# A change to a kernel

A Trainium2 kernel in Tile. Each change is traced through the code before it is run; then its result is given, and at the end why.

## The kernel

This version passes the check below. Lines that stand in the diff are not repeated here, as marked.

~~~python
from collections import defaultdict
from contextlib import ExitStack
import concourse.bass as bass
import concourse.tile as tile
from concourse import mybir
from concourse.masks import make_identity
from concourse._compat import with_exitstack
F32 = mybir.dt.float32
I32 = mybir.dt.int32
AF = mybir.ActivationFunctionType
ALU = mybir.AluOpType
AX = mybir.AxisListType
PSUM = bass.MemoryType.PSUM
DRAM = bass.MemoryType.DRAM
@with_exitstack
def kernel_body(
    ctx: ExitStack,
    tc: tile.TileContext,
    x: bass.AP,
    src: bass.AP,
    mask: bass.AP,
    wqT: bass.AP,
    bq: bass.AP,
    wkT: bass.AP,
    bk: bass.AP,
    wvT: bass.AP,
    bv: bass.AP,
    lut: bass.AP,
    gate_idxT: bass.AP,
    up_idxT: bass.AP,
    down_idxT: bass.AP,
    out: bass.AP,
):
    nc = tc.nc
    P = 128
    B, C, T = x.shape
    HEADS, D = 16, 16
    LUT = lut.shape[0]
    INTER = gate_idxT.shape[1]
    NEG = 1.0e6
    EPS = 1e-5
    QK = 0.25
    NCH = T // P
    NCC = C // P
    NK = B * NCC
# ... lines 46 to 63 stand in the diff
    nc.vector.memset(eps, EPS)
    lut_b = cpool.tile([P, LUT], F32, tag="lut", name="lut_b")
    lut_x = cpool.tile([P, LUT // 2], I32, tag="lutx", name="lut_x")
    wg = wpool.tile([P, NH, INTER], F32, tag="wg", name="wg")
    wu = wpool.tile([P, NH, INTER], F32, tag="wu", name="wu")
    x2_d = [dpool.tile([P, T], F32, tag=f"x2_{k}", name=f"x2_{k}") for k in range(NK)]
    def row_stats(pool, mv, xt, name):
        st = pool.tile([P, 6], F32, tag="bn", name=f"bn_{name}")
        nc.vector.bn_stats(st, xt)
        nc.vector.bn_aggr(mv, st)
    def row_rstd(mv, rstd, nmr):
        nc.scalar.activation(rstd, mv[:, :, 1], AF.Sqrt, bias=eps)
        nc.vector.reciprocal(rstd, rstd)
        nc.vector.scalar_tensor_tensor(nmr, mv[:, :, 0], -1.0, rstd, ALU.mult, ALU.mult)
    lut_i = lut_b.bitcast(I32)
    def look_up(pool, dst, it, name):
        rows, n = it.shape
        v = nc.vector
        def new(tag):
            return pool.tile([P, n], I32, tag=tag, name=f"{tag}_{name}")[:rows]
        m, ops = [], []
        def low():
            m.append(new("b0"))
            v.tensor_scalar(m[0], it, 31, 31, ALU.logical_shift_left, ALU.arith_shift_right)
        def bit(i):
            m.append(new(f"b{i}"))
            v.tensor_scalar(m[i], it, 1 << i, None, ALU.bitwise_and)
        ops.append(low)
        for i in range(1, 4):
            ops.append(lambda i=i: bit(i))
        d = dst.bitcast(I32)
        got = {}
        def leaf(k, to):
            a, c = lut_x[:rows, k : k + 1], lut_i[:rows, 2 * k : 2 * k + 1]
            v.tensor_scalar(to, m[0], a, c, ALU.bitwise_and, ALU.bitwise_xor)
            got[k] = to
        def join(level, k, k2):
            v.copy_predicated(got[k], m[level], got[k2])
        ops.append(lambda: leaf(0, d))
        ops.append(lambda: leaf(1, new("ta")))
        ops.append(lambda: join(1, 0, 1))
        ops.append(lambda: leaf(2, new("tb")))
        ops.append(lambda: leaf(3, new("ta")))
        ops.append(lambda: join(1, 2, 3))
        ops.append(lambda: join(2, 0, 2))
        ops.append(lambda: leaf(4, new("tb")))
        ops.append(lambda: leaf(5, new("ta")))
        ops.append(lambda: join(1, 4, 5))
        ops.append(lambda: leaf(6, new("tc")))
        ops.append(lambda: leaf(7, new("ta")))
        ops.append(lambda: join(1, 6, 7))
        ops.append(lambda: join(2, 4, 6))
        ops.append(lambda: join(3, 0, 4))
        return ops
    xTs = {}
    def load_x2(pool, n, t):
        xt = pool.tile([P, T], F32, tag="x2", name=f"x2_{n}_{t}", bufs=4)
        nc.sync.dma_start(xt, x2_d[4 * n + t])
        return xt
    def prep_stats(pool, n):
        mv = pool.tile([P, 4, 2], F32, tag="mv", name=f"mv_{n}")
        rstd = pool.tile([P, 4], F32, tag="rs", name=f"rs_{n}")
        nmr = pool.tile([P, 4], F32, tag="nr", name=f"nr_{n}")
        xts = [load_x2(pool, n, t) for t in range(4)]
        for t in range(4):
            row_stats(pool, mv[:, t, :], xts[t], f"f{n}_{t}")
        row_rstd(mv, rstd, nmr)
        xTs[n] = xpool.tile([P, NH, 4 * P], F32, tag="xT", name=f"xT_{n}")
        xns = {}
        def norm(t):
            xns[t] = pool.tile([P, T], F32, tag="xn2", name=f"xn2_{n}_{t}", bufs=2)
            nc.vector.tensor_scalar(
# ... lines 136 to 142 stand in the diff
                    pt[:, h * P : (h + 1) * P], xn[:, h * P : (h + 1) * P], ident
                )
            nc.scalar.copy(
                xTs[n][:, :, t * P : (t + 1) * P], pt.rearrange("p (h r) -> p h r", r=P)
            )
        return norm, turn
    with ExitStack() as att:
        ac = att.enter_context(tc.tile_pool(name="att_const", bufs=1))
        p1 = att.enter_context(tc.tile_pool(name="att1", bufs=1))
        p2 = att.enter_context(tc.tile_pool(name="att2", bufs=2))
        pp = att.enter_context(tc.tile_pool(name="att_p", bufs=3))
        lp = att.enter_context(tc.tile_pool(name="lookup", bufs=1))
# ... lines 155 to 168 stand in the diff
        nmr1 = ac.tile([P, NK], F32, tag="nmr1", name="nmr1")
# ... lines 170 to 195 stand in the diff
        def norm1(b, eng):
            xn = inp[b][1]
            for o in range(NCC):
                i = b * NCC + o
                eng.tensor_scalar(
# ... lines 201 to 589 stand in the diff
    ("ctx_2048", False),
    ("mask_Bx1x2048_fk1", False),
    ("L0_xattn_Wq", True),
    ("L0_xattn_bq", False),
    ("L0_xattn_Wk", True),
    ("L0_xattn_bk", False),
    ("L0_xattn_Wv", True),
    ("L0_xattn_bv", False),
    ("L0_ffn_lut", False),
    ("L0_ffn_gate_idx", True),
    ("L0_ffn_up_idx", True),
    ("L0_ffn_down_idx", True),
]
_OUTS = [((16, 256, 512), "float32")]
def kernel(**inputs):
    import numpy as _np
    import concourse.bacc as _bacc
    import concourse.tile as _tile
    from concourse import mybir as _mybir
    from concourse.bass_utils import run_bass_kernel_spmd as _run
    nc = _bacc.Bacc("TRN2", target_bir_lowering=False, num_devices=1)
    arrays, args = {}, []
    for name, turned in _INS:
        a = _np.asarray(inputs[name])
        a = _np.ascontiguousarray(a.T if turned else a)
        arrays[f"in_{name}_dram"] = a
        args.append(
            nc.dram_tensor(
                f"in_{name}_dram", a.shape, _mybir.dt.from_np(a.dtype), kind="ExternalInput"
            ).ap()
        )
    for i, (shape, dtype) in enumerate(_OUTS):
        dt = _mybir.dt.from_np(_np.dtype(dtype))
        args.append(nc.dram_tensor(f"out_{i}_dram", shape, dt, kind="ExternalOutput").ap())
    with _tile.TileContext(nc) as tc:
        kernel_body(tc, *args)
    r = _run(nc, [arrays], core_ids=[0])
    return r.results[0]["out_0_dram"]
~~~

## The check

Each version is built for the chip and then run in the instruction-level simulator with its race detector on. The run must end, and the outputs must be finite and agree with the reference within bounds. A version can fail by a data race, a semaphore race, a deadlock, NaN or inf, wrong values, a read of memory that it has not written, or a refusal by the build. The simulator fills memory that was never written with NaN and refuses most reads of bytes that still belong to an earlier tile. Tile gives a tile its slot at its first write; tiles of one tag take their slots in the order in which the code first writes them, while other ready work may be reordered; a deadlock over slots is found when the kernel is built.

## Change 1, to the kernel above

~~~diff
--- before.py
+++ after.py
@@ -46,18 +46,17 @@
     NU = 2 * NK
     NH = T // P
     NO = (INTER + P - 1) // P
-    AHEAD = 14
-    NSTEP = 8 * NU
+    AHEAD = 7
+    NSTEP = NCH * NU
     PIECE = INTER // 4
     ctx.enter_context(tc.manual_schedule())
     cpool = ctx.enter_context(tc.tile_pool(name="const", bufs=1))
     wpool = ctx.enter_context(tc.tile_pool(name="ffnw", bufs=1))
     rpool = ctx.enter_context(tc.tile_pool(name="res", bufs=2))
-    xpool = ctx.enter_context(tc.tile_pool(name="xT", bufs=2))
+    xpool = ctx.enter_context(tc.tile_pool(name="xT", bufs=3))
     dpool = ctx.enter_context(tc.tile_pool(name="dram", bufs=1, space=DRAM))
-    ps_sc = ctx.enter_context(tc.tile_pool(name="ps_sc", bufs=6, space=PSUM))
-    ps_pv = ctx.enter_context(tc.tile_pool(name="ps_pv", bufs=1, space=PSUM))
-    ps_m = ctx.enter_context(tc.tile_pool(name="ps_m", bufs=1, space=PSUM))
+    ps_a = ctx.enter_context(tc.tile_pool(name="ps_a", bufs=2, space=PSUM))
+    ps_b = ctx.enter_context(tc.tile_pool(name="ps_b", bufs=4, space=PSUM))
     ident = cpool.tile([P, P], F32, tag="ident", name="ident")
     make_identity(nc, ident)
     eps = cpool.tile([P, 1], F32, tag="eps", name="eps")
@@ -136,7 +135,7 @@
                 xns[t], xts[t], rstd[:, t : t + 1], nmr[:, t : t + 1], ALU.mult, ALU.add
             )
         def turn(t):
-            pt = ps_m.tile([P, 512], F32, tag="m", name=f"pt_{n}_{t}")
+            pt = ps_b.tile([P, 512], F32, tag="b", name=f"pt_{n}_{t}")
             xn = xns.pop(t)
             for h in range(NH):
                 nc.tensor.transpose(
@@ -155,14 +154,14 @@
         wq = ac.tile([P, NCC, C], F32, tag="wq", name="wq")
         wk = ac.tile([P, NCC, C], F32, tag="wk", name="wk")
         wv = ac.tile([P, NCC, C], F32, tag="wv", name="wv")
-        bqc = ac.tile([P, NCC], F32, tag="bqc", name="bqc")
-        bkc = ac.tile([P, NCC], F32, tag="bkc", name="bkc")
         bvb = ac.tile([P, C], F32, tag="bvb", name="bvb")
-        mrow = ac.tile([B * NCH, P], F32, tag="mrow", name="mrow")
-        mcol = ac.tile([P, B * NCH], F32, tag="mcol", name="mcol")
+        rows = ac.tile([B * NCH + 2 * NCC, P], F32, tag="rows", name="rows")
+        cols = ac.tile([P, B * NCH + 2 * NCC], F32, tag="cols", name="cols")
+        bqc = cols[:, B * NCH : B * NCH + NCC]
+        bkc = cols[:, B * NCH + NCC : B * NCH + 2 * NCC]
         mrows = ac.tile([P, T], F32, tag="mrows", name="mrows")
         mq16, mk16 = mrows[0:B], mrows[32 : 32 + B]
-        zeros, ones = mrows[64:65], mrows[96:97]
+        zeros, ones = mrows[64:80], mrows[96:104]
         mcomp = ac.tile([P, B, 32], F32, tag="mcomp", name="mcomp")
         mv1 = ac.tile([P, NK, 2], F32, tag="mv1", name="mv1")
         rstd1 = ac.tile([P, NK], F32, tag="rstd1", name="rstd1")
@@ -170,26 +169,24 @@
         qps = [ac.tile([P, T], F32, tag=f"qp{i}", name=f"qp{i}") for i in range(4)]
         kps = [ac.tile([P, T], F32, tag=f"kp{i}", name=f"kp{i}") for i in range(4)]
         vas = [ac.tile([P, NCH, HEADS, 32], F32, tag=f"va{i}", name=f"va{i}") for i in range(2)]
-        def four(row):
-            return row.rearrange("p (o t) -> p o t", o=1).to_broadcast([1, 4, T])
-        def x_of(b):
-            return x[b].rearrange("(o p) t -> p o t", p=P)
-        def load_xs(b):
-            xs = p2.tile([P, NCC, T], F32, tag="xs", name=f"xs_{b}", bufs=2)
-            nc.sync.dma_start(xs, x_of(b))
-            return xs
-        def stats1(b, xs):
+        qds = [dpool.tile([8, 32, T], F32, tag=f"qd{i}", name=f"qd{i}") for i in range(2)]
+        kds = [dpool.tile([8, 32, T], F32, tag=f"kd{i}", name=f"kd{i}") for i in range(2)]
+        def eight(row):
+            return row.rearrange("p (o t) -> p o t", o=1).to_broadcast([1, 8, T])
+        def stats1(b):
             for o in range(NCC):
-                row_stats(p2, mv1[:, b * NCC + o, :], xs[:, o, :], f"a{b}_{o}")
+                xs = rpool.tile([P, T], F32, tag="x2", name=f"xs_{b}_{o}", bufs=4)
+                nc.sync.dma_start(xs, x[b, o * P : (o + 1) * P, :])
+                row_stats(p2, mv1[:, b * NCC + o, :], xs, f"a{b}_{o}")
         def rstd1_of(lo, hi):
             at = slice(lo * NCC, hi * NCC)
             row_rstd(mv1[:, at, :], rstd1[:, at], nmr1[:, at])
         inp = {}
         def load_b(b):
+            xn = p2.tile([P, NCC, T], F32, tag="xn", name=f"xn_{b}")
+            nc.sync.dma_start(xn, x[b].rearrange("(o p) t -> p o t", p=P))
             cx = p2.tile([P, NCC, T], F32, tag="ctx", name=f"ctx_{b}")
             nc.sync.dma_start(cx, src[b].rearrange("(o p) t -> p o t", p=P))
-            xn = p2.tile([P, NCC, T], F32, tag="xn", name=f"xn_{b}")
-            nc.sync.dma_start(xn, x_of(b))
             mb = p2.tile([P, T], F32, tag="mb", name=f"mb_{b}")
             nc.sync.dma_start(mb, mask[b, 0].partition_broadcast(P))
             inp[b] = (cx, xn, mb)
@@ -201,389 +198,376 @@
                     xn[:, o, :], xn[:, o, :], rstd1[:, i : i + 1], nmr1[:, i : i + 1],
                     ALU.mult, ALU.add,
                 )
+        nc.gpsimd.memset(zeros, 0.0)
+        nc.gpsimd.memset(ones, 1.0)
+        nc.gpsimd.dma_start(
+            rows[0 : B * NCH], mask.rearrange("b o (c p) -> (b o c) p", p=P)
+        )
+        for i, w in enumerate((bq, bk)):
+            at = B * NCH + NCC * i
+            nc.gpsimd.dma_start(rows[at : at + NCC], w.rearrange("(o p) -> o p", p=P))
+        nc.gpsimd.dma_start(mq16, mask[:, 0, :])
+        nc.gpsimd.dma_start(mk16, mask[:, 0, :])
         load_b(0)
-        nc.scalar.dma_start(wk, wkT.rearrange("(o p) n -> p o n", p=P))
-        nc.scalar.dma_start(wq, wqT.rearrange("(o p) n -> p o n", p=P))
-        nc.scalar.dma_start(bqc, bq.rearrange("(o p) -> p o", p=P))
-        nc.scalar.dma_start(bkc, bk.rearrange("(o p) -> p o", p=P))
-        nc.scalar.dma_start(mq16, mask[:, 0, :])
-        nc.scalar.dma_start(mk16, mask[:, 0, :])
-        nc.scalar.dma_start(mrow, mask.rearrange("b o (c p) -> (b o c) p", p=P))
-        nc.scalar.dma_start(wv, wvT.rearrange("(o p) n -> p o n", p=P))
-        nc.scalar.dma_start(bvb, bv.partition_broadcast(P))
-        nc.scalar.dma_start(lut_b, lut.partition_broadcast(P))
+        nc.sync.dma_start(wk, wkT.rearrange("(o p) n -> p o n", p=P))
+        nc.sync.dma_start(wq, wqT.rearrange("(o p) n -> p o n", p=P))
+        for i in range(2):
+            for d in (qds[i], kds[i]):
+                nc.sync.dma_start(
+                    d[:, 16:32, :].rearrange("h r t -> r h t"),
+                    zeros.rearrange("r (o t) -> r o t", o=1).to_broadcast([16, 8, T]),
+                )
+            nc.sync.dma_start(kds[i][:, 17, :], ones)
+        nc.sync.dma_start(wv, wvT.rearrange("(o p) n -> p o n", p=P))
+        nc.sync.dma_start(bvb, bv.partition_broadcast(P))
+        nc.sync.dma_start(lut_b, lut.partition_broadcast(P))
+        for t in vas:
+            nc.gpsimd.memset(t, 1.0)
         for h in range(8):
             nc.gpsimd.dma_start(
                 mcomp[16 * h : 16 * (h + 1)], mask[:, 0, :].rearrange("b (a f) -> a b f", f=32)
             )
-        nc.gpsimd.memset(zeros, 0.0)
-        nc.gpsimd.memset(ones, 1.0)
-        for t in kps + qps:
-            nc.gpsimd.memset(t, 0.0)
-        for t in kps:
-            nc.gpsimd.dma_start(t[17 : P : 32, :], four(ones))
-        for t in vas:
-            nc.gpsimd.memset(t, 1.0)
-        stats1(0, inp[0][1])
+        for o in range(NCC):
+            row_stats(p2, mv1[:, o, :], inp[0][1][:, o, :], f"a0_{o}")
         rstd1_of(0, 1)
         norm1(0, nc.vector)
-        nc.vector.tensor_scalar(bqc, bqc, QK, None, ALU.mult)
         nc.vector.tensor_scalar(mq16, mq16, NEG, None, ALU.mult)
         nc.vector.tensor_scalar(mk16, mk16, -1.0, None, ALU.add)
-        even, odd = lut_i.rearrange("p (k two) -> p two k", two=2)[:, 0], lut_i.rearrange(
-            "p (k two) -> p two k", two=2
-        )[:, 1]
-        nc.vector.tensor_tensor(lut_x, even, odd, ALU.bitwise_xor)
-        pm = ps_m.tile([P, 512], F32, tag="m", name="pmcol")
-        nc.tensor.transpose(pm[:, : B * NCH], mrow, ident[: B * NCH, : B * NCH])
-        nc.scalar.copy(mcol, pm[:, : B * NCH])
-        nat, mbank = {}, {}
-        def project(k, which, o):
+        pc = ps_b.tile([P, 512], F32, tag="b", name="pcols")
+        n = B * NCH + 2 * NCC
+        nc.tensor.transpose(pc[:, :n], rows, ident[:n, :n])
+        nc.vector.tensor_copy(cols, pc[:, :n])
+        nc.vector.tensor_scalar(bqc, bqc, QK, None, ALU.mult)
+        def lut_diff():
+            pairs = lut_i.rearrange("p (k two) -> p two k", two=2)
+            nc.vector.tensor_tensor(lut_x, pairs[:, 0], pairs[:, 1], ALU.bitwise_xor)
+        nat = {}
+        def project(k, which):
             b, oc = divmod(k, NCC)
             cx, xn, mb = inp[b]
             w, src_t = (wk, cx) if which == "k" else (wq, xn)
-            if o == 0:
-                mbank[0] = ps_m.tile([P, 512], F32, tag="m", name=f"p{which}_{k}")
-            nc.tensor.matmul(
-                mbank[0], w[:, o, oc * P : (oc + 1) * P], src_t[:, o, :],
-                start=(o == 0), stop=(o == NCC - 1),
-            )
-            if o == NCC - 1:
-                t = p1.tile([P, T], F32, tag=f"nat{which}", name=f"nat{which}_{k}")
-                if which == "k":
-                    nc.scalar.activation(t, mbank[0], AF.Identity, bias=bkc[:, oc : oc + 1])
-                else:
-                    nc.scalar.activation(
-                        t, mbank[0], AF.Identity, bias=bqc[:, oc : oc + 1], scale=QK
-                    )
-                nc.gpsimd.tensor_tensor(t, t, mb, ALU.mult)
-                nat[which, k] = t
-        def spread(k, e):
+            ps = ps_b.tile([P, 512], F32, tag="b", name=f"p{which}_{k}")
+            for o in range(NCC):
+                nc.tensor.matmul(
+                    ps, w[:, o, oc * P : (oc + 1) * P], src_t[:, o, :],
+                    start=(o == 0), stop=(o == NCC - 1),
+                )
+            t = p1.tile([P, T], F32, tag=f"nat{which}", name=f"nat{which}_{k}")
+            if which == "k":
+                nc.scalar.activation(t, ps, AF.Identity, bias=bkc[:, oc : oc + 1])
+            else:
+                nc.scalar.activation(t, ps, AF.Identity, bias=bqc[:, oc : oc + 1], scale=QK)
+            nc.gpsimd.tensor_tensor(t, t, mb, ALU.mult)
+            nat[which, k] = t
+        def send(k, which):
+            b = k // NCC
+            d, m16 = (kds, mk16) if which == "k" else (qds, mq16)
+            nc.sync.dma_start(d[k % 2][:, 16, :], eight(m16[b : b + 1]))
+            nc.sync.dma_start(d[k % 2][:, 0:16, :], nat.pop((which, k)))
+        def fetch(k, e):
             i = 2 * (k % 2) + e
-            b = k // NCC
-            for which, tiles, m16 in (("k", kps, mk16), ("q", qps, mq16)):
-                f = nat[which, k]
-                for j in range(4):
-                    at = 32 * j + 16 * e
-                    nc.sync.dma_start(tiles[i][32 * j : 32 * j + 16, :], f[at : at + 16, :])
-                nc.sync.dma_start(tiles[i][16 : P : 32, :], four(m16[b : b + 1]))
-                if e == 1:
-                    nat.pop((which, k))
-            nc.sync.dma_start(qps[i][17 : P : 32, :], four(zeros))
+            for d, tiles in ((kds, kps), (qds, qps)):
+                nc.sync.dma_start(tiles[i], d[k % 2].rearrange("(j e) r t -> e j r t", e=2)[e])
         def project_v(k, i):
             b, half = divmod(k, 2)
             cx = inp[b][0]
             c = 2 * half + i
-            if i == 0:
-                mbank[0] = ps_m.tile([P, 512], F32, tag="m", name=f"pv_{b}_{half}")
-            ps = mbank[0]
+            ps = ps_b.tile([P, 512], F32, tag="b", name=f"pv_{b}_{c}")
             for o in range(NCC):
                 nc.tensor.matmul(
-                    ps[:, i * C : (i + 1) * C], cx[:, o, c * P : (c + 1) * P], wv[:, o, :],
+                    ps[:, :C], cx[:, o, c * P : (c + 1) * P], wv[:, o, :],
                     start=(o == 0), stop=(o == NCC - 1),
                 )
-            if i == 1:
-                vt = p1.tile([P, 2, C], F32, tag="vt", name=f"vt_{b}_{half}")
-                nc.scalar.copy(vt, ps.rearrange("p (c n) -> p c n", n=C))
-                va = vas[b % 2]
-                for cc in range(2):
-                    nc.gpsimd.tensor_tensor(vt[:, cc], vt[:, cc], bvb, ALU.add)
-                for cc in range(2):
-                    c = 2 * half + cc
-                    m = mcol[:, b * NCH + c : b * NCH + c + 1]
-                    v4 = vt[:, cc].rearrange("p (h e d) -> p e h d", e=2, d=D)
-                    a4 = va[:, c].rearrange("p (h e) d -> p e h d", e=2)
-                    for e in range(2):
-                        nc.gpsimd.tensor_scalar(
-                            a4[:, e, :, 16 * e : 16 * e + 16], v4[:, e], m, None, ALU.mult
+            vt = p2.tile([P, C], F32, tag="vt", name=f"vt_{b}_{c}")
+            nc.scalar.copy(vt, ps[:, :C])
+            nc.gpsimd.tensor_tensor(vt, vt, bvb, ALU.add)
+            v4 = vt.rearrange("p (h e d) -> p e h d", e=2, d=D)
+            a4 = vas[b % 2][:, c].rearrange("p (h e) d -> p e h d", e=2)
+            m = cols[:, b * NCH + c : b * NCH + c + 1]
+            for e in range(2):
+                nc.gpsimd.tensor_scalar(
+                    a4[:, e, :, 16 * e : 16 * e + 16], v4[:, e], m, None, ALU.mult
+                )
+        nms, pts, us = {}, {}, {}
+        def scores(sa, sb):
+            ua, ca = divmod(sa, NCH) if sa is not None else (None, None)
+            ub, cb = divmod(sb, NCH) if sb is not None else (None, None)
+            if ca == 0:
+                nms[ua] = p2.tile([P, 4, NCH], F32, tag="nm", name=f"nm_{ua}")
+            if sb is not None:
+                pts[sb] = pp.tile([P, 4, T], F32, tag="pt", name=f"pt_{ub}_{cb}")
+            pairs = []
+            for half in range(2):
+                pa = None
+                pbs = {}
+                if sa is not None:
+                    pa = ps_a.tile([P, 2, 512], F32, tag="a", name=f"pa_{ua}_{ca}_{half}")
+                for jj in range(2):
+                    if sa is not None:
+                        j = 2 * half + jj
+                        at = slice(32 * j, 32 * j + 32)
+                        nc.tensor.matmul(
+                            pa[:, jj, :], qps[ua % 4][at, ca * P : (ca + 1) * P],
+                            kps[ua % 4][at, :], start=True, stop=True,
                         )
-        nms, pts, accs, us = {}, {}, {}, {}
-        def quad(a, p):
-            prods = []
-            half = p % 2 if a is None else a % 2
-            if a is not None:
-                u, r = divmod(a, 8)
-                c = r // 2
-                if r == 0:
-                    nms[u] = p2.tile([P, NCH, 4], F32, tag="nm", name=f"nm_{u}")
-                qp, kp = qps[u % 4], kps[u % 4]
-                for jj in range(2):
-                    j = 2 * half + jj
-                    prods.append((jj, "a", u, c, j, qp, kp))
-            if p is not None:
-                u, r = divmod(p, 8)
-                c = r // 2
-                qp, kp = qps[u % 4], kps[u % 4]
-                ph = 1 - (p % 2)
-                if r % 2 == 0:
-                    pts[u, c] = pp.tile([P, 4, T], F32, tag="pt", name=f"pt_{u}_{c}")
-                for jj in range(2):
-                    prods.append((jj, "b", u, c, 2 * ph + jj, qp, kp))
-            prods.sort(key=lambda w: (w[0], w[1]))
-            made = []
-            for jj, kind, u, c, j, qp, kp in prods:
-                ps = ps_sc.tile([P, 512], F32, tag="sc", name=f"p{kind}_{u}_{c}_{j}")
-                w, m = (qp, kp) if kind == "a" else (kp, qp)
-                r = 32 * j
-                nc.tensor.matmul(
-                    ps, w[r : r + 32, c * P : (c + 1) * P], m[r : r + 32, :],
-                    start=True, stop=True,
-                )
-                made.append((kind, u, c, j, ps))
-            for kind, u, c, j, ps in made:
-                if kind == "a":
+                    if sb is not None:
+                        j = 2 * (1 - half) + jj
+                        at = slice(32 * j, 32 * j + 32)
+                        pb = ps_b.tile([P, 512], F32, tag="b", name=f"pb_{ub}_{cb}_{j}")
+                        nc.tensor.matmul(
+                            pb, kps[ub % 4][at, cb * P : (cb + 1) * P],
+                            qps[ub % 4][at, :], start=True, stop=True,
+                        )
+                        pbs[j] = pb
+                pairs.append((half, pa, pbs))
+            for half, pa, pbs in pairs:
+                if pa is not None:
                     nc.vector.tensor_reduce(
-                        nms[u][:, c, j : j + 1], ps, AX.X, ALU.max, negate=True
+                        nms[ua][:, 2 * half : 2 * half + 2, ca], pa, AX.X, ALU.max, negate=True
                     )
-                else:
-                    nc.scalar.activation(pts[u, c][:, j, :], ps, AF.Exp)
+                for j, pb in pbs.items():
+                    nc.scalar.activation(pts[sb][:, j, :], pb, AF.Exp)
         def turn_max(u):
-            ps = ps_m.tile([P, 512], F32, tag="m", name=f"pmx_{u}")
-            nm = nms.pop(u).rearrange("p c j -> p (c j)")
+            ps = ps_b.tile([P, 512], F32, tag="b", name=f"pmx_{u}")
+            nm = nms.pop(u).rearrange("p j c -> p (j c)")
             nc.tensor.transpose(ps[: 4 * NCH, :P], nm, ident)
             mx = p2.tile([4 * NCH, P], F32, tag="mx", name=f"mx_{u}")
             nc.scalar.copy(mx, ps[: 4 * NCH, :P])
-            for c in range(NCH):
-                nc.sync.dma_start(
-                    qps[u % 4][17 : P : 32, c * P : (c + 1) * P], mx[4 * c : 4 * c + 4, :]
-                )
-        def apply_v(u, c):
+            nc.sync.dma_start(
+                qps[u % 4][17 : P : 32, :].rearrange("j (c t) -> j c t", t=P), mx
+            )
+        def apply_v(u, half):
             k, e = divmod(u, 2)
             b, oc = divmod(k, NCC)
-            va = vas[b % 2]
-            if c == 0:
-                accs[u] = ps_pv.tile([P, 512], F32, tag="pv", name=f"pv_{u}")
-            pt = pts.pop((u, c))
-            for j in range(4):
-                nc.tensor.matmul(
-                    accs[u][32 * j : 32 * j + 32, :], va[:, c, 8 * oc + 2 * j + e, :], pt[:, j, :],
-                    start=(c == 0), stop=(c == NCH - 1),
-                )
-            if c == NCH - 1:
-                us[u] = rpool.tile([P, T], F32, tag=f"us{e}", name=f"us_{u}")
-                nc.scalar.copy(us[u], accs.pop(u))
+            ps = ps_b.tile([P, 512], F32, tag="b", name=f"pv_{u}_{half}")
+            for i in range(2):
+                c = 2 * half + i
+                pt = pts.pop(NCH * u + c)
+                for j in range(4):
+                    nc.tensor.matmul(
+                        ps[32 * j : 32 * j + 32, :], vas[b % 2][:, c, 8 * oc + 2 * j + e, :],
+                        pt[:, j, :], start=(i == 0), stop=(i == 1),
+                    )
+            us[u, half] = rpool.tile([P, T], F32, tag=f"us{half}", name=f"us_{u}_{half}")
+            nc.scalar.copy(us[u, half], ps)
         dens, rbs = {}, {}
+        def add_halves(u):
+            a, b = us[u, 0], us.pop((u, 1))
+            nc.gpsimd.tensor_tensor(a, a, b, ALU.add)
         def take_sums(k, e):
             if e == 0:
-                dens[k] = rpool.tile([P, 32], F32, tag="den", name=f"den_{k}")
-            for j in range(4):
-                d = dens[k][32 * j + 16 * e : 32 * j + 16 * e + 16, :]
-                at = 32 * j + 16 * (1 - e)
-                s = us[2 * k + e][at : at + 1, :]
-                nc.sync.dma_start(d, s.rearrange("p (a f) -> p a f", f=32))
+                dens[k] = p2.tile([P, 32], F32, tag="den", name=f"den_{k}")
+            s = us[2 * k + e, 0][16 * (1 - e) : P : 32, :]
+            nc.sync.dma_start(
+                dens[k][64 * e : 64 * e + 64, :], s.rearrange("j (a f) -> j a f", f=32)
+            )
         def merge(k):
-            b = us.pop(2 * k + 1)
+            a, b = us[2 * k, 0], us.pop((2 * k + 1, 0))
             for j in range(4):
                 at = slice(32 * j + 16, 32 * j + 32)
-                nc.sync.dma_start(us[2 * k][at, :], b[at, :])
+                nc.sync.dma_start(a[at, :], b[at, :])
         def invert(k):
             d = dens[k]
             nc.vector.reciprocal(d, d)
             nc.vector.tensor_tensor(d, d, mcomp[:, k // NCC, :], ALU.mult)
         def send_sums(k):
-            dd = dpool.tile([8, T], F32, tag=f"dd{k % 2}", name=f"dd_{k}")
-            nc.sync.dma_start(dd.rearrange("h (a f) -> (h a) f", f=32), dens.pop(k))
-            rbs[k] = dd
+            d = dens.pop(k)
+            rd = dpool.tile([8, T], F32, tag=f"rd{k % 2}", name=f"rd_{k}")
+            for e in range(2):
+                nc.sync.dma_start(
+                    rd.rearrange("(j e) t -> e j t", e=2)[e], d[64 * e : 64 * e + 64, :]
+                )
+            rbs[k] = rd
         def spread_sums(k):
-            rb = rpool.tile([P, T], F32, tag="rb", name=f"rb_{k}")
+            rb = rpool.tile([P, T], F32, tag="rb", name=f"rb_{k}", bufs=1)
             nc.sync.dma_start(
-                rb,
-                rbs[k].rearrange("h (o t) -> h o t", o=1).to_broadcast([8, 16, T]),
+                rb, rbs[k].rearrange("h (o t) -> h o t", o=1).to_broadcast([8, 16, T])
             )
             b, oc = divmod(k, NCC)
-            xr = rpool.tile([P, T], F32, tag="xr", name=f"xr_{k}")
+            xr = rpool.tile([P, T], F32, tag="xr", name=f"xr_{k}", bufs=1)
             nc.sync.dma_start(xr, x[b, oc * P : (oc + 1) * P, :])
             rbs[k] = (rb, xr)
         def finish_rows(k):
             rb, xr = rbs.pop(k)
-            u = us.pop(2 * k)
+            u = us.pop((2 * k, 0))
             nc.gpsimd.tensor_tensor(u, u, rb, ALU.mult)
             nc.gpsimd.tensor_tensor(u, u, xr, ALU.add)
             nc.sync.dma_start(x2_d[k], u)
-        lumps, after = {}, defaultdict(list)
+        lumps, after = defaultdict(list), defaultdict(list)
+        for u in range(NU):
+            lumps[4 * u + 2].append(lambda u=u: apply_v(u, 0))
+            lumps[4 * u + 4].append(lambda u=u: apply_v(u, 1))
+            after[4 * u + 5].append(lambda u=u: add_halves(u))
         for k in range(NK):
-            t = 16 * k
-            for i, s in enumerate((t - 31, t - 29)):
-                lumps[s] = lambda k=k, i=i: project(k, "k", i)
-            for i, s in enumerate((t - 25, t - 23)):
-                lumps[s] = lambda k=k, i=i: project(k, "q", i)
-            for i, s in enumerate((t - 19, t - 17)):
-                lumps[s] = lambda k=k, i=i: project_v(k, i)
-            lumps[t - 5] = lambda k=k: turn_max(2 * k)
-            lumps[t + 5] = lambda k=k: turn_max(2 * k + 1)
-            after[t - 21].append(lambda k=k: spread(k, 0))
-            after[t - 16].append(lambda k=k: spread(k, 1))
-            after[t + 10].append(lambda k=k: take_sums(k, 0))
-            after[t + 18].append(lambda k=k: (take_sums(k, 1), merge(k)))
-            after[t + 21].append(lambda k=k: invert(k))
-            after[t + 22].append(lambda k=k: send_sums(k))
-            after[t + 24].append(lambda k=k: spread_sums(k))
-            after[t + 27].append(lambda k=k: finish_rows(k))
+            t = 8 * k
+            lumps[t - 17].append(lambda k=k: project(k, "k"))
+            lumps[t - 13].append(lambda k=k: project(k, "q"))
+            lumps[t - 15].append(lambda k=k: project_v(k, 0))
+            lumps[t - 11].append(lambda k=k: project_v(k, 1))
+            lumps[t - 3].append(lambda k=k: turn_max(2 * k))
+            lumps[t + 1].append(lambda k=k: turn_max(2 * k + 1))
+            after[t - 15].append(lambda k=k: send(k, "k"))
+            after[t - 12].append(lambda k=k: send(k, "q"))
+            after[t - 10].append(lambda k=k: fetch(k, 0))
+            after[t - 8].append(lambda k=k: fetch(k, 1))
+            after[t + 6].append(lambda k=k: take_sums(k, 0))
+            after[t + 10].append(lambda k=k: (take_sums(k, 1), merge(k)))
+            after[t + 12].append(lambda k=k: invert(k))
+            after[t + 13].append(lambda k=k: send_sums(k))
+            after[t + 14].append(lambda k=k: spread_sums(k))
+            after[t + 16].append(lambda k=k: finish_rows(k))
         for b in range(1, B):
-            after[max(-33, 32 * b - 52)].append(lambda b=b: load_b(b))
-            after[32 * b - 40].append(lambda b=b: norm1(b, nc.gpsimd))
-        xss = {}
-        for n, b in enumerate(range(1, B)):
-            s = -31 + 2 * n if b < 4 else 8 * (b - 4)
-            after[s - 4].append(lambda b=b: xss.update({b: load_xs(b)}))
-            after[s].append(lambda b=b: stats1(b, xss.pop(b)))
+            after[16 * b - 26].append(lambda b=b: load_b(b))
+            after[16 * b - 19].append(lambda b=b: norm1(b, nc.gpsimd))
+            after[-14 + b if b < 4 else 4 * (b - 4)].append(lambda b=b: stats1(b))
         for lo, hi in ((1, 4), (4, 10), (10, B)):
-            s = -26 if lo == 1 else 8 * (hi - 4) - 6
+            s = -10 if lo == 1 else 4 * (hi - 4) - 3
             after[s].append(lambda lo=lo, hi=hi: rstd1_of(lo, hi))
+        after[-10].append(lut_diff)
         pieces = [
             (w, idx, h, k)
             for k in range(4)
             for w, idx in ((wg, gate_idxT), (wu, up_idxT))
             for h in range(NH)
         ]
-        def load_piece(i):
+        EARLY = 24
+        its = {}
+        def load_piece(pool, i):
             w, idx, h, k = pieces[i]
-            it = lp.tile([P, PIECE], I32, tag="idx", name=f"idx_{i}", bufs=2)
+            it = pool.tile([P, PIECE], I32, tag="idx", name=f"idx_{i}", bufs=2)
             nc.sync.dma_start(it, idx[h * P : (h + 1) * P, k * PIECE : (k + 1) * PIECE])
-            return it
-        its = {}
-        def piece_ops(i):
-            w, idx, h, k = pieces[i]
-            return look_up(lp, w[:, h, k * PIECE : (k + 1) * PIECE], its[i], f"{i}")
-        def next_piece(i):
-            if i + 1 < len(pieces):
-                its[i + 1] = load_piece(i + 1)
-        queue = []
-        state = {"piece": 0, "ops": []}
-        def fill_step(credit):
-            spent = state.get("over", 0.0)
-            while spent < credit:
-                if not state["ops"]:
-                    i = state["piece"]
-                    if i >= len(pieces):
-                        break
-                    if i not in its:
-                        its[i] = load_piece(i)
-                    state["ops"] = piece_ops(i)
-                    next_piece(i)
-                    state["piece"] = i + 1
-                state["ops"].pop(0)()
-                spent += LOOKUP_US
-            state["over"] = spent - credit
-        LOOKUP_US = 0.33
-        its[0] = load_piece(0)
-        first = min(after)
-        last_event = max(after)
-        total_steps = NSTEP + 2
+            its[i] = it
+        def lookups(pool, lo, hi):
+            load_piece(pool, lo)
+            for i in range(lo, hi):
+                w, idx, h, k = pieces[i]
+                ops = look_up(pool, w[:, h, k * PIECE : (k + 1) * PIECE], its.pop(i), f"{i}")
+                if i + 1 < hi:
+                    load_piece(pool, i + 1)
+                for op in ops:
+                    op()
+                    yield
+        early = lookups(lp, 0, EARLY)
         blocks = {}
-        for s in range(first, total_steps):
-            a = s + AHEAD
-            a = a if 0 <= a < NSTEP else None
-            p = s if 0 <= s < NSTEP else None
-            if a is not None or p is not None:
-                quad(a, p)
-            if s >= 2 and s % 2 == 0:
-                u, r = divmod(s - 2, 8)
-                if u < NU:
-                    apply_v(u, r // 2)
-            if s in lumps:
-                lumps.pop(s)()
+        for s in range(min(min(after), min(lumps)), NSTEP + 2):
+            sa = s + AHEAD if 0 <= s + AHEAD < NSTEP else None
+            sb = s if 0 <= s < NSTEP else None
+            if sa is not None or sb is not None:
+                scores(sa, sb)
+            for fn in lumps.pop(s, ()):
+                fn()
             for fn in after.pop(s, ()):
                 fn()
-            if s >= -14:
-                fill_step(0.39)
-            if s in (NSTEP - 34, NSTEP - 18):
-                n = (s - NSTEP + 34) // 16
+            if s >= -AHEAD:
+                for _ in range(2 if s % 8 else 1):
+                    next(early, None)
+            if s in (NSTEP - 17, NSTEP - 9):
+                n = (s - NSTEP + 17) // 8
                 blocks[n] = prep_stats(rpool, n)
-            if NSTEP - 32 <= s < NSTEP:
-                n, t2 = divmod(s - NSTEP + 32, 16)
-                if t2 in (0, 6, 8, 12):
-                    blocks[n][0]((0, 6, 8, 12).index(t2))
-                if t2 in (1, 7, 9, 13):
-                    blocks[n][1]((1, 7, 9, 13).index(t2))
+            if s >= NSTEP - 16:
+                n, t2 = divmod(s - NSTEP + 16, 8)
+                if n < 2:
+                    if t2 % 2 == 0:
+                        blocks[n][0](t2 // 2)
+                    else:
+                        blocks[n][1](t2 // 2)
+        for s in sorted(lumps):
+            for fn in lumps[s]:
+                fn()
         for s in sorted(after):
             for fn in after[s]:
                 fn()
-        fill_step(1e9)
+        for _ in early:
+            pass
     with ExitStack() as ffn:
         wd_pool = ffn.enter_context(tc.tile_pool(name="wd", bufs=1))
         lp = ffn.enter_context(tc.tile_pool(name="lookup2", bufs=1))
         f1 = ffn.enter_context(tc.tile_pool(name="ffn1", bufs=1))
-        f2 = ffn.enter_context(tc.tile_pool(name="ffn2", bufs=2))
         wd = wd_pool.tile([P, NO, T], F32, tag="wd", name="wd")
         nblocks = NK // 4
+        FIRST = 3
         def rows_of(o):
             return min(P, INTER - o * P)
-        dops, dits = [], {}
-        def load_d(o):
-            it = lp.tile([P, T], I32, tag="idxd", name=f"idx_d{o}", bufs=2)
-            rows = rows_of(o)
-            nc.sync.dma_start(it[:rows], down_idxT[o * P : o * P + rows, :])
-            dits[o] = it[:rows]
-        load_d(0)
-        left = {"o": 0}
-        def fill_d(n):
-            for _ in range(n):
-                if not dops:
-                    o = left["o"]
-                    if o >= NO:
-                        return
-                    dops.extend(look_up(lp, wd[: rows_of(o), o, :], dits[o], f"d{o}"))
-                    if o + 1 < NO:
-                        load_d(o + 1)
-                    left["o"] = o + 1
-                dops.pop(0)()
-        hts = {}
-        def gate_up(n, between=None):
-            xT = xTs.pop(n)
-            hts[n] = []
+        def lookups_d():
             for o in range(NO):
                 rows = rows_of(o)
-                at = slice(o * P, o * P + rows)
-                pg = ps_sc.tile([P, 512], F32, tag="sc", name=f"pg_{n}_{o}")
-                pu = ps_sc.tile([P, 512], F32, tag="sc", name=f"pu_{n}_{o}")
-                for ps, w in ((pg, wg), (pu, wu)):
-                    for h in range(NH):
-                        nc.tensor.matmul(
-                            ps[:rows], w[:, h, at], xT[:, h, :],
-                            start=(h == 0), stop=(h == NH - 1),
-                        )
-                sg = f2.tile([P, 4 * P], F32, tag="sg", name=f"sg_{n}_{o}")
-                nc.scalar.activation(sg[:rows], pg[:rows], AF.Silu)
-                ht = f1.tile([P, 4 * P], F32, tag="ht", name=f"ht_{n}_{o}", bufs=2 * NO + 2)
-                nc.vector.tensor_tensor(ht[:rows], sg[:rows], pu[:rows], ALU.mult)
-                hts[n].append((ht, rows))
-                if between is not None:
-                    between(o)
-        def down(n, between=None):
+                it = lp.tile([P, T], I32, tag="idx", name=f"idx_d{o}", bufs=2)
+                nc.sync.dma_start(it[:rows], down_idxT[o * P : o * P + rows, :])
+                for op in look_up(lp, wd[:rows, o, :], it[:rows], f"d{o}"):
+                    op()
+                    yield
+        hts = {n: [] for n in range(nblocks)}
+        def gate_up(n, o):
+            rows = rows_of(o)
+            at = slice(o * P, o * P + rows)
+            ps = ps_a.tile([P, 2, 512], F32, tag="a", name=f"pgu_{n}_{o}")
+            for i, w in enumerate((wg, wu)):
+                for h in range(NH):
+                    nc.tensor.matmul(
+                        ps[:rows, i, :], w[:, h, at], xTs[n][:, h, :],
+                        start=(h == 0), stop=(h == NH - 1),
+                    )
+            sg = rpool.tile([P, 4 * P], F32, tag="us0", name=f"sg_{n}_{o}")
+            nc.scalar.activation(sg[:rows], ps[:rows, 0, :], AF.Silu)
+            ht = f1.tile([P, 4 * P], F32, tag="ht", name=f"ht_{n}_{o}", bufs=FIRST * NO + 2)
+            nc.vector.tensor_tensor(ht[:rows], sg[:rows], ps[:rows, 1, :], ALU.mult)
+            hts[n].append((ht, rows))
+        def down(n):
             hs = hts.pop(n)
-            xrs = [load_x2(f2, n, t) for t in range(4)]
+            xrs = []
             for t in range(4):
-                po = ps_sc.tile([P, 512], F32, tag="sc", name=f"po_{n}_{t}")
+                xrs.append(f1.tile([P, T], F32, tag="xd", name=f"xd_{n}_{t}", bufs=2))
+                nc.sync.dma_start(xrs[t], x2_d[4 * n + t])
+                po = ps_b.tile([P, 512], F32, tag="b", name=f"po_{n}_{t}")
                 for o, (ht, rows) in enumerate(hs):
                     nc.tensor.matmul(
                         po, ht[:rows, t * P : (t + 1) * P], wd[:rows, o, :],
                         start=(o == 0), stop=(o == NO - 1),
                     )
-                ob = f2.tile([P, T], F32, tag="ob", name=f"ob_{n}_{t}", bufs=3)
+                ob = rpool.tile([P, T], F32, tag="us1", name=f"ob_{n}_{t}")
                 nc.vector.tensor_tensor(ob, po, xrs[t], ALU.add)
                 b, o = divmod(4 * n + t, NCC)
                 nc.sync.dma_start(out[b, o * P : (o + 1) * P, :], ob)
         def preparing(n):
-            if n >= nblocks:
-                return None
             fn = {}
-            def between(o):
-                if o == 1:
+            def at(i):
+                if n >= nblocks:
+                    return
+                if i == 0:
                     fn["norm"], fn["turn"] = prep_stats(rpool, n)
-                if o in (2, 4, 6, 8):
-                    fn["norm"](o // 2 - 1)
-                if o in (3, 5, 7, 9):
-                    fn["turn"](o // 2 - 1)
-            return between
-        gate_up(0, lambda o: fill_d(10))
-        prep2 = preparing(2)
-        gate_up(1, lambda o: (fill_d(10), prep2(o)))
-        fill_d(1000)
-        down(0)
-        down(1)
-        for n in range(2, nblocks):
-            gate_up(n, preparing(n + 1))
+                elif 1 <= i <= 8:
+                    fn["turn" if i % 2 == 0 else "norm"]((i - 1) // 2)
+            return at
+        late = lookups(lp, EARLY, len(pieces))
+        late_d = lookups_d()
+        def fill(n):
+            for _ in range(n):
+                if next(late, 1) == 1:
+                    next(late_d, None)
+        prep = preparing(2)
+        for i in range(9):
+            prep(i)
+        for o in range(NO):
+            for n in range(FIRST):
+                gate_up(n, o)
+                fill(11)
+        for _ in late:
+            pass
+        for _ in late_d:
+            pass
+        for n in range(FIRST):
+            xTs.pop(n)
+        prep = preparing(FIRST)
+        for n in range(FIRST):
+            down(n)
+            for i in range(3 * n, 3 * n + 3):
+                prep(i)
+        for n in range(FIRST, nblocks):
+            prep = preparing(n + 1)
+            for o in range(NO):
+                gate_up(n, o)
+                prep(o)
+            xTs.pop(n)
             down(n)
 _INS = [
     ("x", False),
~~~

### Trace

1. Hunks in order.
 - Constants: `AHEAD` 14 to 7, `NSTEP = NCH * NU` = 4*64 = 256. `xT` goes to 3 slots. The PSUM pools become `ps_a` (2 slots of [P,2,512]) and `ps_b` (4 slots).
 - `turn` takes a `ps_b` tile.
 - `rows`/`cols` replace `mrow`, `mcol`, `bqc` and `bkc`. `zeros` has 16 partitions, `ones` has 8.
 - DRAM staging `qds`/`kds` is added. `stats1` uses tag `x2`. The load order changes.
 - `project`, `send` and `fetch` replace the old spread. `scores` does four heads per step. `apply_v` works in halves with tags `us0`/`us1`. The `den` order and the step tables change.
 - The lookups become generators. The FFN handles three blocks first, with `sg` on `us0` and `ob` on `us1`.

2. PSUM. `ps_a` holds 2*4096 B = 4 banks and `ps_b` holds 4 banks, 8 in all. In `scores`, both halves are multiplied before any reduce: two `pa` tiles fill two slots and four `pb` tiles fill four. Each row tile j writes its own bank (`pa[:, jj, :]`, or its own `pb`), so no two row tiles meet in a bank. This fits exactly.

3. `rows`: 64 + 4 = 68 partitions, filled by the mask DMA (0..63), bq (64..65) and bk (66..67). The transpose reads `rows` with `ident[:n, :n]`, n = 68, into [128, 68]. `cols` is then copied whole, and `bqc` is columns 64..65, scaled after the copy. All bytes are written before they are read.

4. Staging. Are rows 16..31 of every head defined? Zeros go to `d[:, 16:32, :]`, ones go to row 17 of `kds`, `send` writes row 16 and rows 0..15. Source `zeros` has partition dim 16 first, with the eight copies in a later dim of step 0. `fetch` reads heads 2j+e into rows 32j, which matches the old placement. Row 17 of q arrives as zero before the max pass. Closed.

5. Reuse of `qps`. For unit 2k, `fetch(k, 0)` runs at t-10 (t = 8k). The previous owner, unit 2k-4, finishes its exp scores at step 4(2k-4)+3 = t-13. For e=1 the steps are t-8 against t-9. The max pass of 2k begins at t-7 and `turn_max` runs at t-3, after `ca` = 3 at t-4. The exp pass starts at t. First trip k=0: fetch -10, scores -7, turn -3. Ordered.

6. `turn_max`: nm is (j c), so mx row 4j+c goes to `[j, c, t]` of partitions 17+32j. The later dims stay inside a partition. The order is right.

7. Values. `apply_v(u, half)` sums two chunks with start at i=0. The M=32 outputs lie in separate quadrants, so `start` of one j leaves the others alone, as the Trainium skill's PSUM page states for the zero region. `add_halves` restores the sum. The denominators sit at rows 16(1-e)+32j. `dens` holds (e, j, a) and `send_sums` unpacks it into `(j e) t`. `mcomp` repeats the same mask for every head, so the new head order does no harm.

8. Slots of `pt`, 3 of them. At step 4u+2 tiles 4u, 4u+1 and 4u+2 are live, then `apply_v(u, 0)` ends two. At 4u+4 tiles 4u+2, 4u+3 and 4u+4 are live, then `apply_v(u, 1)` ends two. Exactly enough.

9. Slots of `us0`. The line is `rpool.tile([P, T], F32, tag=f"us{half}", ...)` with no `bufs`, and `rpool` has `bufs=2`. The old tag was `us{e}`, which gave even and odd units two slots each. Now every unit's first half shares two. Lifetimes:
 - unit 2k: written at t+2, last read by `finish_rows(k)` at t+16;
 - unit 2k+1: written at t+6, last read by `merge(k)` at t+10;
 - unit 2k+2: written at t+10;
 - unit 2k+3: written at t+14.
 At t+14, units 2k and 2k+2 hold the two slots, so unit 2k+3 has none until `finish_rows(k)`, two steps further on. Already at t+10 the lumps come before `after`, so unit 2k+2's write precedes `merge(k)` in the code.

10. Is that only a stall? Take k=0. Step 10: the ScalarE copy to `us_2_0` needs `us_1_0` released by the merge DMAs. Those follow on sync and need only `add_halves(1)` from step 9, so engines in code order could get through. Step 14: the copy to `us_3_0` needs a slot held by `us_0_0` (until step 16) or `us_2_0` (until `finish_rows(1)` at 24). ScalarE stops there. Step 15 is t'-17 for k'=4 (t'=32), so `project(4, "k")` issues a ScalarE activation behind the stopped copy, then `nc.gpsimd.tensor_tensor(t, t, mb, ALU.mult)`, which needs that activation. Step 16: `finish_rows(0)` is two GpSimd operations behind that multiply, and the release of `us_0_0` needs them. Copy, activation, multiply, `finish_rows`, release, copy: a cycle when each engine keeps the code's order. The Trainium skill's PSUM page gives the ScalarE and GpSimdE queues as strict FIFO.

11. Can another order escape it? The data of `finish_rows(0)` do not depend on `us_3_0`. A scheduler that moves ready work past the blocked copy could issue `finish_rows(0)` first, and `ps_b` would keep three slots moving meanwhile. The body however runs under `ctx.enter_context(tc.manual_schedule())`, whose name says the written order is kept. Its definition is not printed, so this escape is open but unlikely.

12. Other tags. `den` (2 slots) lives t+6..t+13 with a period of 8. `rb` and `xr` (1 slot each) live t+14..t+16. `natk` lives t-17..t-15. `xn`/`ctx` of batch b load at 16b-26, after batch b-2's last use at 16b-35. `vas` is rewritten at 16b-15, after the last reader at 16b-16. `us1` lives 4u+4..4u+5. All close in code order; only `us0` does not.

13. Tail and FFN. `prep_stats` runs at steps 239 and 247. Block 0's last norm is at 246, so the four `x2` slots are free. `xT` has three live tiles for three slots. `ht` has 3*NO+2 slots for 3*NO live. `xd` has two slots with immediate use. `lut_diff` at -10 precedes the first lookup at -7. `INTER` is not shown, so the SBUF total cannot be formed.

14. Weighing. Addressing, values and PSUM close. The one fault is the `us0` tag: three live tiles on two slots, first at step 10 and as a closed cycle at steps 14 to 16. If code order is kept, the build should meet it as a slot deadlock on every schedule. The remaining chance of a pass rests on reordering around the blocked copy.

Verdict before the run: it deadlocks (chance of passing: 27 in 100).

### Result

The version deadlocked.

~~~text
DeadlockException: Deadlock detected!
Tile us_3_0_1005 (needed by I-1006, InstTensorCopy from kernel.py::352) is waiting for a slot of tag 'us0' of pool 'res' (bufs=2); all of that tag's slots are held by us_0_0_524, us_2_0_840.
Tile pb_3_3_1_1032 (needed by I-1033, InstMatmult from kernel.py::317) is waiting for a slot of tag 'b' of pool 'ps_b' (bufs=4); all of that tag's slots are held by pb_3_3_0_1029, pb_3_3_2_1022, pb_3_3_3_1025, pv_3_0_996.
If the tiles on a line above must be live at the same time, raise bufs= for their tag or give some of them another tag.
  line 608, in kernel: with _tile.TileContext(nc) as tc:
~~~

## Trying a fix

Step 9 found it, and step 10 closed the cycle: `us_3_0` waits on tag `us0` (bufs=2), held by `us_0_0` and `us_2_0`; the `pb_3_3_1` line, where `pv_3_0` holds a `ps_b` slot, follows. `us0` needs three slots; `us1` can give one up.

~~~diff
--- before.py
+++ after.py
@@ -349,5 +349,7 @@
                         pt[:, j, :], start=(i == 0), stop=(i == 1),
                     )
-            us[u, half] = rpool.tile([P, T], F32, tag=f"us{half}", name=f"us_{u}_{half}")
+            us[u, half] = rpool.tile(
+                [P, T], F32, tag=f"us{half}", name=f"us_{u}_{half}", bufs=3 - 2 * half
+            )
             nc.scalar.copy(us[u, half], ps)
         dens, rbs = {}, {}
@@ -508,5 +510,5 @@
                         start=(h == 0), stop=(h == NH - 1),
                     )
-            sg = rpool.tile([P, 4 * P], F32, tag="us0", name=f"sg_{n}_{o}")
+            sg = rpool.tile([P, 4 * P], F32, tag="us0", name=f"sg_{n}_{o}", bufs=3)
             nc.scalar.activation(sg[:rows], ps[:rows, 0, :], AF.Silu)
             ht = f1.tile([P, 4 * P], F32, tag="ht", name=f"ht_{n}_{o}", bufs=FIRST * NO + 2)
@@ -525,5 +527,5 @@
                         start=(o == 0), stop=(o == NO - 1),
                     )
-                ob = rpool.tile([P, T], F32, tag="us1", name=f"ob_{n}_{t}")
+                ob = rpool.tile([P, T], F32, tag="us1", name=f"ob_{n}_{t}", bufs=1)
                 nc.vector.tensor_tensor(ob, po, xrs[t], ALU.add)
                 b, o = divmod(4 * n + t, NCC)
~~~

With three slots, `us_3_0` takes the one `merge(0)` frees at step 10, and `us_4_0` at step 18 the one `finish_rows(0)` frees at 16. One `us1` slot suffices: written at 4u+4, read at 4u+5, next written at 4u+8; `ob` waits for its store. The two tags still hold four tiles, so the SBUF total is unchanged. The remaining risk is a fault that the deadlock hid, perhaps in the DRAM staging; a pass is likelier than not. Chance of passing: 76 in 100.

The patched version passed the check.

The run confirms that no deadlock or later fault is left for the check; the patched version was not run on a chip. The patch removes the wait that closed the cycle. With `us1` at `bufs=1`, each `ob` add waits for the previous store. Leaving `us1` and `ob` at two slots would also remove that wait, at one more tile of SBUF; no run tested whether that tile fits.

## Why change 1 failed

The rule is in the code and the message: a first write that finds every slot of its tag held must wait, and it deadlocks when each release that could end the wait needs work behind it. `tag=f"us{half}"` made all first halves share the two slots of `rpool`. Before the change `us{e}` kept even and odd units apart, with two slots each.

What the trace left out is TensorE. Step 15 is to write four `pb` tiles before any of its own `AF.Exp` is issued, those exps stand behind the stopped copy, and the pending second operand of that copy, its PSUM tile, holds the fourth slot. TensorE therefore stops before `project(4, "k")`; the GpSimd multiply of that call waits on it, and `finish_rows(0)` comes later still.

On a chip. The build stops while the instructions are being ordered, so no program exists and nothing reaches a chip.

The trace in hindsight. The verdict was right, and steps 9 and 10 decided it. Step 11's "`ps_b` would keep three slots moving meanwhile" holds only if the exps too pass the blocked copy, and the message shows that they did not: `pv_3_0` holds one slot, and step 15 needs four for `pb` tiles whose exps lie behind the stopped copy, so all four are stuck. Step 11 also leaned on the name of `manual_schedule()`; the result settles that no reordering rescued this case. The SBUF total left open in step 13 is settled for the patched version, which passed with the two `us` tags still at four slots of the same size, three and one.

To carry over. When a change alters which tiles share a tag, list each tile's first write and last use, read or write, in step numbers and compare the peak count with the tag's `bufs`. A peak above `bufs` means a wait, as for `us_2_0` at step 10; it is a deadlock only when every release that could end the wait needs work behind it. So follow the engine that stalls, and see which PSUM slots it leaves held and which releases need it.
